# A change to a kernel

A Trainium2 kernel in raw Bass. Each change is traced through the code before it is run; then its result is given, and at the end why.

## The inputs

From the reference program:

~~~python
kernel_name = 'mk_gnn_preln_d4_gnn_r8_6fb394'
~~~

The reference program's inputs, by name, type and shape:

~~~text
x: float32 [6250, 96]
src: int32 [200000]
dst: int32 [200000]
edge_attr_32: float32 [200000, 32]
L0_gnn_W1_l: float32 [96, 96]
L0_gnn_b1: float32 [96]
L0_gnn_W1_r: float32 [96, 96]
L0_gnn_W2_l: float32 [96, 96]
L0_gnn_b2: float32 [96]
L0_gnn_W2_r: float32 [96, 96]
L1_gnn_W_self: float32 [96, 96]
L1_gnn_W_neigh: float32 [96, 96]
L1_gnn_b: float32 [96]
L2_gnn_W1_msg: float32 [96, 96]
L2_gnn_W1_edge: float32 [32, 96]
L2_gnn_W1_root: float32 [96, 96]
L2_gnn_b1: float32 [96]
L2_gnn_W2_msg: float32 [96, 96]
L2_gnn_W2_edge: float32 [32, 96]
L2_gnn_W2_root: float32 [96, 96]
L2_gnn_b2: float32 [96]
L3_gnn_W1: float32 [96, 96]
L3_gnn_b1: float32 [96]
L3_gnn_W2: float32 [96, 96]
L3_gnn_b2: float32 [96]
L3_gnn_gn1_w: float32 [96]
L3_gnn_gn1_b: float32 [96]
L3_gnn_gn1_a: float32 [96]
L3_gnn_gn2_w: float32 [96]
L3_gnn_gn2_b: float32 [96]
L3_gnn_gn2_a: float32 [96]
~~~

## The kernel

This version passes the check below. Parts that the changes do not touch are left out, as marked.

~~~python
from contextlib import ExitStack
import concourse.bass as bass
from concourse import mybir
P = 128
N, E, D, DE = 6250, 200000, 96, 32
TILES = -(-N // P)
NPAD = TILES * P
GROUP = 7
GROUPS = TILES // GROUP
HALF = 16
STEP = 2 * HALF
STEPS = -(-E // (P * STEP))
SLOTS = STEPS * STEP
TAIL = E - (P - 1) * SLOTS
MAIN, REST = 112, 15
QUAD = P // DE
BIG = 3.4028235e38
PAD_NODE = 8191
SRC_BITS = 13
WIN = 8
WINDOWS = NPAD // WIN
ROW = 32
ROWS = P * SLOTS // ROW
WIN_TILES = 3
WIN_ROWS = WIN_TILES * P // ROW
WIN_GROUP = 112
WIN_GROUPS = WINDOWS // WIN_GROUP
WIN_BLOCKS = TILES // WIN_GROUPS
QUARTER = 4
HOT_ROWS = QUARTER * WIN_TILES
CELLS = WIN * TILES
MAX_COUNT = 16.0
A_BUFS = 4
PARTS = 3
EPS = 1e-5
WEIGHTS = ["L0_gnn_W1_l", "L0_gnn_W1_r", "L0_gnn_W2_l", "L0_gnn_W2_r", "L1_gnn_W_self",
           "L1_gnn_W_neigh", "L2_gnn_W1_msg", "L2_gnn_W1_root", "L2_gnn_W2_msg",
           "L2_gnn_W2_root", "L3_gnn_W1", "L3_gnn_W2"]
BIASES = {"L0_gnn_W1_l": "L0_gnn_b1", "L0_gnn_W2_l": "L0_gnn_b2", "L1_gnn_W_self": "L1_gnn_b",
          "L2_gnn_W1_root": "L2_gnn_b1", "L2_gnn_W2_root": "L2_gnn_b2",
          "L3_gnn_W1": "L3_gnn_b1", "L3_gnn_W2": "L3_gnn_b2"}
NORMS = ["L3_gnn_gn1_w", "L3_gnn_gn1_b", "L3_gnn_gn1_a", "L3_gnn_gn2_w", "L3_gnn_gn2_b",
         "L3_gnn_gn2_a"]
STAGES = [
# ... lines 45 to 53 left out
    ("norm",),
    ("project", [("h", "L2_gnn_W1_msg")], "copy", "agg"),
    ("edges", "agg", "max", "some"),
    ("project", [("h", "L2_gnn_W1_root")], "leaky", "h2"),
    ("project", [("h2", "L2_gnn_W2_msg")], "copy", "agg"),
    ("edges", "agg", "max", "some"),
    ("project", [("h2", "L2_gnn_W2_root")], "leaky_add", "x"),
    ("norm",),
    ("edges", "h", "sum", "some"),
    ("project", [("agg", "L3_gnn_W1")], "copy", "agg2"),
    ("graphnorm", 0, "h", "h2"),
    ("edges", "h2", "sum", "some"),
    ("project", [("agg", "L3_gnn_W2")], "copy", "agg2"),
    ("graphnorm", 1, "h2", "x"),
]
def numbered():
    seen = {}
    for i, s in enumerate(STAGES):
        yield i, seen.get(s[0], 0), s
        seen[s[0]] = seen.get(s[0], 0) + 1
PASSES = [s for s in STAGES if s[0] == "edges"]
LOADS = 2 + len(WEIGHTS) + len(BIASES) + 2 * QUAD + len(NORMS)
class Chain:
    def __init__(self, engine, sem):
        self.engine, self.sem, self.n, self.reg, self.per = engine, sem, 0, None, 0
    def __call__(self, ins):
        self.n += 1
        ins.then_inc(self.sem, 1)
        self.engine.wait_ge(self.sem, self.n if self.reg is None else self.reg * self.per + self.n)
    def enter(self, reg, per, first=0):
        self.reg, self.per, self.at, self.first = reg, per, self.n, first
        self.n -= first * per
    def leave(self, trips):
        assert self.n == self.at + self.per - self.first * self.per
        self.n, self.reg = self.at + self.per * trips, None
def place(k):
    how = PASSES[k][2]
    return how, sum(s[2] == how for s in PASSES[:k])
def build(nc, a, out):
    f32, bf16, i32, f8 = mybir.dt.float32, mybir.dt.bfloat16, mybir.dt.int32, mybir.dt.float8e4
    ALU = mybir.AluOpType
    ACT = mybir.ActivationFunctionType
    AX = mybir.AxisListType
    with ExitStack() as ctx:
        def sb(name, shape, dt=f32):
            return ctx.enter_context(nc.sbuf_tensor(name, shape, dt))
        def sem(name):
            return ctx.enter_context(nc.semaphore(name))
        table = nc.dram_tensor("table", (NPAD, D), f32, kind="Internal").ap()
        running = nc.dram_tensor("running", (P * SLOTS, D), f32, kind="Internal").ap()
        keys = nc.dram_tensor("keys", (ROWS, ROW), i32, kind="Internal").ap()
        sample_rows = nc.dram_tensor("sample_rows", (P, SLOTS // ROW), f32, kind="Internal").ap()
        starts = nc.dram_tensor("starts", (NPAD + 1,), f32, kind="Internal").ap()
        adjacency = nc.dram_tensor("adjacency", (TILES, P, TILES * P // 2), bf16, kind="Internal").ap()
        edge_tail = nc.dram_tensor("edge_tail", (SLOTS, DE), f32, kind="Internal").ap()
        x = sb("x_sb", [P, TILES, D])
        h = sb("h_sb", [P, TILES, D])
        h2 = sb("h2_sb", [P, TILES, D])
        agg = sb("agg_sb", [P, TILES, D])
        tmp = sb("tmp_sb", [P, TILES, D])
        node_tile = {"x": x, "h": h, "h2": h2, "agg": agg, "agg2": tmp}
        src = sb("src_sb", [P, SLOTS + STEP], i32)
        dst_f = sb("dst_f", [P, SLOTS])
        keep = sb("keep", [P, SLOTS])
        idx_stage = sb("idx_stage", [P, 2, HALF], i32)
        keep_stage = sb("keep_stage", [P, 2, HALF])
        edge_buf = sb("edge_buf", [P, 2 * HALF * (2 * D + DE)])
        msg = edge_buf[:, 0:2 * HALF * D].rearrange("p (b s f) -> p b s f", b=2, f=D)
        run = edge_buf[:, 2 * HALF * D:4 * HALF * D].rearrange("p (b s f) -> p b s f", b=2, f=D)
        ea = edge_buf[:, 4 * HALF * D:].rearrange("p (b s f) -> p b s f", b=2, f=DE)
        parts = edge_buf[:, 0:TILES * PARTS * D // 2].bitcast(bf16).rearrange("p (t k f) -> p t k f", k=PARTS, f=D)
        a_buf = sb("a_buf", [P, A_BUFS, TILES, P], f8)
        part_sum = sb("part_sum", [P, 2, D])
        eaT = sb("eaT", [P, 2, HALF // QUAD, P])
        fix_row = sb("fix_row", [P, D])
        fixed = sb("fixed", [P, D])
        chainT = sb("chainT", [D, P + 1])
        ident = sb("ident", [P, P])
        ones = sb("ones", [P, P])
        over = sb("over", [P, 4 * TILES])
        neg_max = sb("neg_max", [P, 1])
        bad = sb("bad", [P, 2])
        ok_i = sb("ok_i", [P, 1], i32)
        edges_i = sb("edges_i", [1, 1], i32)
        win_i = sb("win_i", [WIN_GROUP, WIN_GROUPS], i32)
        v_w = sb("v_w", [WIN_GROUP, WIN_GROUPS])
        v_n = sb("v_n", [P, TILES])
        node_i = sb("node_i", [P, TILES], i32)
        samples = sb("samples", [P, TILES])
        firsts = sb("firsts", [P, P])
        find_w = [sb(f"find_w{i}", [WIN_GROUP, WIN_GROUPS]) for i in range(2)]
        find_n = [sb(f"find_n{i}", [P, TILES]) for i in range(2)]
        idx_w = sb("idx_w", [WIN_GROUP, WIN_GROUPS], i32)
        idx_n = sb("idx_n", [P, TILES], i32)
        need_w = sb("need_w", [WIN_GROUP, WIN_GROUPS])
        base_w = sb("base_w", [WIN_GROUP, WIN_GROUPS])
        ramp = sb("ramp", [WIN_GROUP, WIN_GROUPS, WIN_ROWS], i32)
        ramp_f = sb("ramp_f", [WIN_GROUP, WIN_GROUPS, WIN_ROWS])
        rows_w = sb("rows_w", [WIN_GROUP, WIN_GROUPS, WIN_ROWS], i32)
        cols = sb("cols", [P, 2, HOT_ROWS * P // (WIN * QUARTER), 2], mybir.dt.int16)
        start_n = sb("start_n", [P, TILES])
        iota_c = sb("iota_c", [P, CELLS], mybir.dt.int16)
        def inside(tile, at, shape, dt):
            n = 1
            for v in shape[1:]:
                n *= v
            size = {f32: 4, i32: 4, bf16: 2, f8: 1}[dt]
            assert at * 4 + n * size <= TILES * D * 4 and n * size % 4 == 0
            v = tile[:, :, :].rearrange("p t f -> p (t f)")[0:shape[0], at:at + n * size // 4]
            v = v if dt == f32 else v.bitcast(dt)
            names = "abcd"[:len(shape) - 1]
            if len(names) == 1:
                return v
            return v.rearrange(f"p ({' '.join(names)}) -> p {' '.join(names)}",
                               **{c: m for c, m in zip(names, shape[1:])})
        part_i = inside(agg, 0, [P, SLOTS], i32)
        key_i = inside(h2, 0, [P, SLOTS], i32)
        near_w = inside(agg, SLOTS, [WIN_GROUP, WIN_GROUPS, P], f32)
        samples_w = inside(agg, SLOTS + WIN_GROUPS * P, [WIN_GROUP, WIN_GROUPS, SLOTS // ROW], f32)
        keys_w = inside(agg, 2 * SLOTS, [WIN_GROUP, WIN_GROUPS, ROW], i32)
        near_n = inside(tmp, SLOTS, [P, TILES, P], bf16)
        samples_n = inside(x, 0, [P, TILES, SLOTS // ROW], f32)
        keys_n = inside(x, TILES * TILES, [P, TILES, ROW], i32)
        a_stage = inside(h, 0, [P, TILES, P], f8)
        win_keys = inside(h, SLOTS, [WIN_GROUP, 2, WIN_TILES * P], i32)
        win_tmp = inside(h, SLOTS + 2 * WIN_TILES * P, [WIN_GROUP, 2, WIN_TILES * P], i32)
        decoded = inside(h, SLOTS + 4 * WIN_TILES * P, [WIN_GROUP, 2, 2, WIN_TILES * P], f32)
        colsT = inside(h2, 0, [P, 2, WINDOWS // QUARTER, WIN_TILES, QUARTER], f32)
        cell_hot = inside(tmp, 0, [P, 2, HOT_ROWS, CELLS], bf16)
        low_hot = inside(agg, 0, [P, 2, HOT_ROWS, P], bf16)
        junk = inside(agg, HOT_ROWS * P, [P, 2, QUARTER * CELLS], f32)
        count = sb("count", [P, TILES])
        end_i = sb("end_i", [P, TILES], i32)
        some = sb("some", [P, TILES])
        mean_scale = sb("mean_scale", [P, TILES])
        stat = sb("stat", [P, 2, TILES])
        prev_i = sb("prev_i", [P, 1], i32)
        col = sb("col", [P, 8])
        first_i = sb("first_i", [P, 1], i32)
        start_i = sb("start_i", [P, 1], i32)
        wide = sb("wide", [P, D])
        crossT = sb("crossT", [D, P])
        w_all = sb("w_all", [D + 1, len(WEIGHTS), D])
        w_edge = sb("w_edge", [P, 2, QUAD, D])
        norm_p = sb("norm_p", [P, len(NORMS), D])
        node_stage = sb("node_stage", [P, 2, GROUP, D])
        nodeT = sb("nodeT", [D + 1, 2, GROUP, P])
        g_sum = sb("g_sum", [P, D])
        g_a = sb("g_a", [P, D])
        g_b = sb("g_b", [P, D])
        g_c = sb("g_c", [P, D])
        ps = ctx.enter_context(nc.psum_tensor("ps", [P, 8, 512], f32))
# ... lines 206 to 210 left out
        ps_edge = ps[:, 2:6, 0:QUAD * D]
        ps_dec = ps[:, 0:2 * WIN_TILES, CELLS:CELLS + WIN_GROUP].rearrange("p (v k) n -> p v k n", v=2)
        ps_cells = ps[:, :, 0:CELLS].rearrange("p (b w) c -> p b w c", b=2)
        ps_bad = ps[:, 7, 0:1]
# ... lines 215 to 220 left out
        loaded = sem("loaded")
# ... lines 222 to 240 left out
        def edge_set(name, passes):
            return dict(
# ... lines 243 to 246 left out
                scanned=[sem(f"{name}_scanned{i}") for i in range(2)],
                stored=[sem(f"{name}_stored{i}") for i in range(2)],
                lastT_ready=sem(f"{name}_lastT_ready"),
                chain_ready=sem(f"{name}_chain_ready"),
# ... lines 251 to 275 left out
        build_hot = sem("build_hot")
        cells_ready = sem("cells_ready")
        cells_copied = sem("cells_copied")
        block_stored = sem("block_stored")
        stage_free = sem("stage_free")
        bad_ready = sem("bad_ready")
        bad_summed = sem("bad_summed")
        ok_ready = sem("ok_ready")
        dense_steps = sem("dense_steps")
        parts_ready = sem("parts_ready")
        a_loaded = [sem(f"a_loaded{i}") for i in range(A_BUFS)]
        a_used = [sem(f"a_used{i}") for i in range(A_BUFS)]
        acc_used = sem("acc_used")
        out_stored = sem("out_stored")
        marks = sem("marks")
        EDGE_PARTS = [(0, MAIN), (MAIN, P - 1), (P - 1, P)]
        def by_tile(v):
            return v.rearrange("(t p) f -> p t f", p=P)
        running_rows = running.rearrange("(p s) f -> p (s f)", p=P)
        dst_i = tmp[:, :, :].bitcast(i32).rearrange("p t f -> p (t f)")[:, 0:SLOTS]
        scratch = h[:, :, :].rearrange("p t f -> p (t f)")[:, 0:SLOTS]
        valid, prev_f, join, full, cross, first_n, first_f, start_f = (col[:, i:i + 1] for i in range(8))
        LAST = TILES - 1
        LAST_N = N - LAST * P
        block = ctx.enter_context(nc.Block())
        @block.sync
        def _(sp):
            def load_edges(to, v, done):
                for p0, p1 in EDGE_PARTS:
                    part = v[p0 * SLOTS:min(p1 * SLOTS, E)]
                    w = part.shape[0] // (p1 - p0)
                    sp.dma_start(to[p0:p1, 0:w], part.rearrange("(p s) -> p s", s=w)).then_inc(done, 16)
            def store_running(r, hf, q, n):
                sp.wait_ge(q["scanned"][hf], r + STEPS * n + 2)
                sp.dma_start(running_rows[:, bass.ds(r * (STEP * D) + hf * HALF * D, HALF * D)],
                             run[:, hf, :, :].rearrange("p s f -> p (s f)")).then_inc(q["stored"][hf], 16)
            def load_attributes(r, hf):
                at = bass.ds(r * (STEP * DE) + hf * HALF * DE, HALF * DE)
                for p0, p1 in EDGE_PARTS:
                    v = a["edge_attr_32"][p0 * SLOTS:p1 * SLOTS, :] if p1 < P else edge_tail
                    sp.dma_start(ea[p0:p1, hf, :, :].rearrange("p s f -> p (s f)"),
                                 v.rearrange("(p s) f -> p (s f)", s=SLOTS)[:, at]).then_inc(ea_loaded[hf], 16)
            sp.sem_inc(stage_free, 1)
            sp.wait_ge(zeroed, 1)
            for i, q in enumerate(sets.values()):
                for hf in range(2):
                    sp.dma_start(running_rows[:, (2 * i + hf) * HALF * D:(2 * i + hf + 1) * HALF * D],
                                 run[:, hf, :, :].rearrange("p s f -> p (s f)")).then_inc(q["stored"][hf], 16)
            load_edges(dst_i, a["dst"], dst_loaded)
            with nc.allow_non_contiguous_dma(reason="one word for each partition"):
                sp.dma_start(prev_i[1:P, :], a["dst"][SLOTS - 1:(P - 1) * SLOTS:SLOTS].unsqueeze(1)
                             ).then_inc(dst_loaded, 16)
            load_edges(src, a["src"], src_loaded)
            sp.wait_ge(keys_made, 1)
            sp.dma_start(keys.rearrange("(p r) c -> p (r c)", p=P), key_i).then_inc(keys_stored, 16)
            sp.dma_start(sample_rows, samples[:, :]).then_inc(keys_stored, 16)
            sp.dma_start(edge_tail[0:TAIL, :], a["edge_attr_32"][E - TAIL:E, :]).then_inc(loaded, 16)
            sp.dma_start(edge_tail[TAIL:SLOTS, :].rearrange("(p q) f -> p (q f)", p=64),
                         run[0:64, :, :, :].rearrange("p a s f -> p (a s f)")[:, 0:(SLOTS - TAIL) * DE // 64]
                         ).then_inc(loaded, 16)
            for i, name in enumerate(WEIGHTS):
                sp.dma_start(w_all[0:D, i, :], a[name]).then_inc(loaded, 16)
                if name in BIASES:
                    sp.dma_start(w_all[D:D + 1, i, :], a[BIASES[name]].unsqueeze(0)).then_inc(loaded, 16)
            for i, name in enumerate(("L2_gnn_W1_edge", "L2_gnn_W2_edge")):
                for q in range(QUAD):
                    sp.dma_start(w_edge[q * DE:(q + 1) * DE, i, q, :], a[name]).then_inc(loaded, 16)
            for i, name in enumerate(NORMS):
                sp.dma_start(norm_p[:, i, :], a[name].unsqueeze(0).to_broadcast([P, D])).then_inc(loaded, 16)
            def store_blocks(first, end):
                with sp.Fori(first, end) as r:
                    sp.wait_ge(cells_copied, r * 4 + 4 + 2)
                    sp.sem_inc(marks, 1)
                    sp.dma_start(adjacency[bass.ds(r, 1), :, :].rearrange("a p n -> (a p) n"),
                                 a_stage.rearrange("p t n -> p (t n)").bitcast(bf16)).then_inc(block_stored, 16)
                    sp.wait_ge(block_stored, r * 16 + 16)
                    sp.sem_inc(stage_free, 1)
            store_blocks(0, 6 * WIN_BLOCKS)
            sp.wait_ge(starts_made, 1)
            with nc.allow_non_contiguous_dma(reason="single words: one for each node"):
                sp.dma_start(starts[1:NPAD + 1].rearrange("(t p) -> p t", p=P), find_n[1][:, :]
                             ).then_inc(starts_stored, 16)
                sp.dma_start(starts[0:1].unsqueeze(0), keep[0:1, 0:1]).then_inc(starts_stored, 16)
                sp.wait_ge(starts_stored, 32)
                sp.dma_start(start_n[:, :], starts[0:NPAD].rearrange("(t p) -> p t", p=P)).then_inc(starts_loaded, 16)
            store_blocks(6 * WIN_BLOCKS, TILES)
            sp.wait_ge(ok_ready, 1)
            dense = sp.value_load(ok_i[0:1, 0:1], min_val=0, max_val=1)
            for i, k, stage in numbered():
                if stage[0] != "edges":
                    continue
                how, n = place(k)
                q = sets[how]
                if how == "sum":
                    with sp.If(dense):
                        with sp.Fori(0, GROUPS) as r:
                            for b in range(GROUP):
                                uses = len(range(b % A_BUFS, GROUP, A_BUFS))
                                sp.wait_ge(a_used[b % A_BUFS], r * uses + uses * GROUPS * n + b // A_BUFS + 1)
                                sp.dma_start(a_buf[:, b % A_BUFS, :, :].rearrange("p t n -> p (t n)").bitcast(bf16),
                                             adjacency[bass.ds(r * GROUP + b, 1), :, :].rearrange("a p n -> (a p) n")
                                             ).then_inc(a_loaded[b % A_BUFS], 16)
                    with sp.Else():
                        sp.wait_ge(stage_done, i)
                        sp.dma_start(by_tile(table), node_tile[stage[1]][:, :, :]).then_inc(q["table_stored"], 16)
                        with sp.Fori(0, STEPS) as r:
                            for hf in range(2):
                                store_running(r, hf, q, n)
                else:
                    sp.wait_ge(stage_done, i)
                    sp.dma_start(by_tile(table), node_tile[stage[1]][:, :, :]).then_inc(q["table_stored"], 16)
                    for hf in range(2):
                        load_attributes(0, hf)
                    with sp.Fori(0, STEPS - 1) as r:
                        for hf in range(2):
                            store_running(r, hf, q, n)
# ... lines 392 to 400 left out
        def _(pool):
# ... lines 402 to 405 left out
            pool.iota(iota_c[:, :], pattern=[[1, CELLS]], base=0, channel_multiplier=0)
            pool.iota(win_i[:, :], pattern=[[WIN_GROUP, WIN_GROUPS]], base=0, channel_multiplier=1)
            pool.iota(ramp[:, :, :], pattern=[[0, WIN_GROUPS], [1, WIN_ROWS]], base=0, channel_multiplier=0)
            pool.iota(node_i[:, :], pattern=[[P, TILES]], base=1, channel_multiplier=1)
            pool.iota(start_i[:, :], pattern=[[0, 1]], base=0, channel_multiplier=SLOTS).then_inc(ready, 1)
            def gather(to, frm, idx, done):
                pool.indirect_dma_start(to, None, frm, bass.IndirectOffsetOnAxis(ap=idx, axis=0)
                                        ).then_inc(done, 16)
            pool.wait_ge(keys_stored, 32)
            for i, (to, frm, idx) in enumerate(((samples_w, sample_rows, idx_w), (keys_w, keys, idx_w))):
                pool.wait_ge(find_ready, i + 1)
                for g in range(WIN_GROUPS):
                    gather(to[:, g, :], frm, idx[:, g:g + 1], found[i])
            pool.wait_ge(rows_ready, 1)
            for g in range(WIN_GROUPS):
                if g >= 2:
                    pool.wait_ge(decoded_ready, g - 1)
                for row in range(WIN_ROWS):
                    gather(win_keys[:, g % 2, row * ROW:(row + 1) * ROW], keys, rows_w[:, g, row:row + 1],
                           win_gathered[g % 2])
            for i, (to, frm) in enumerate(((samples_n, sample_rows), (keys_n, keys))):
                pool.wait_ge(find_ready, i + 3)
                for t in range(TILES):
                    gather(to[:, t, :], frm, idx_n[:, t:t + 1], found[i + 2])
            pool.wait_ge(nodes_found, 1)
            pool.dma_start(x[:, 0:LAST, :], by_tile(a["x"][0:LAST * P, :])).then_inc(x_loaded, 16)
            pool.dma_start(x[0:LAST_N, LAST, :], a["x"][LAST * P:N, :]).then_inc(x_loaded, 16)
            def edge_pass(q, n):
                with pool.Fori(0, STEPS) as r:
                    for hf in range(2):
                        pool.wait_ge(q["table_stored"], 16 * (n + 1))
                        pool.wait_ge(q["idx_ready"][hf], r + (STEPS + 1) * n + 1)
                        pool.wait_ge(q["scanned"][hf], r + STEPS * n + 1)
                        pool.sem_inc(marks, 1)
                        for s in range(HALF):
                            gather(msg[:, hf, s, :], table, idx_stage[:, hf, s:s + 1], q["gathered"][n][hf])
                for hf in range(2):
                    pool.wait_ge(q["stored"][hf], 16 * STEPS * (n + 1) + 16)
                gather(fix_row[:, :], running, first_i[:, :], q["row_gathered"])
                pool.wait_ge(q["row_fixed"], n + 1)
                pool.indirect_dma_start(running, bass.IndirectOffsetOnAxis(ap=first_i[:, :], axis=0),
                                        fixed[:, :], None).then_inc(q["row_stored"], 16)
                pool.wait_ge(q["row_stored"], 16 * (n + 1))
                for t in range(TILES):
                    gather(agg[:, t, :], running, end_i[:, t:t + 1], q["agg_gathered"])
            pool.wait_ge(ok_ready, 1)
            dense = pool.value_load(ok_i[0:1, 0:1], min_val=0, max_val=1)
            for i, k, stage in numbered():
                if stage[0] != "edges":
                    continue
                how, n = place(k)
                if how == "max":
                    edge_pass(sets[how], n)
                else:
                    with pool.If(1 - dense):
                        edge_pass(sets[how], n)
        @block.scalar
        def _(act):
            for s in (lhs_ready, *eaT_ready):
                act.sem_inc(s, 1)
            act.sem_inc(cells_copied, 2)
            def copy_keys(g):
                act.wait_ge(dec_turned, g + 1)
                at = slice(g * WIN_GROUP // QUARTER, (g + 1) * WIN_GROUP // QUARTER)
                for v in range(2):
                    act.copy(colsT[:, v, at, :, :].rearrange("p q j w -> p j q w"),
                             ps_dec[:, v, :, :].rearrange("p j (q w) -> p j q w", w=QUARTER)
                             ).then_inc(colsT_ready, 1)
            copy_keys(0)
            for g in range(WIN_GROUPS):
                if g + 1 < WIN_GROUPS:
                    copy_keys(g + 1)
                with act.Fori(g * WIN_BLOCKS, (g + 1) * WIN_BLOCKS) as r:
                    act.wait_ge(stage_free, r + 1)
                    for c in range(4):
                        cells = ps_cells[:, c % 2, :, :]
                        act.wait_ge(cells_ready, r * 4 + c + 3)
                        act.activation(junk[:, c % 2, :].rearrange("p (w c) -> p w c", c=CELLS), cells, ACT.Relu,
                                       bias=neg_max[:, :], accum_out=over[:, bass.ds(r * 4 + c, 1)])
                        act.copy(a_stage[:, :, c * 32:(c + 1) * 32].rearrange("p t (w d) -> p w d t", d=WIN),
                                 cells.rearrange("p w (d t) -> p w d t", t=TILES), saturate=False
                                 ).then_inc(cells_copied, 1)
            roots = 0
            for i, k, stage in numbered():
                act.wait_ge(stage_done, i)
                if stage[0] in ("norm", "graphnorm"):
                    roots += 1
                    v = stat[:, 1, :] if stage[0] == "norm" else g_b[:, :]
                    act.wait_ge(std_in, roots)
                    act.activation(v, v, ACT.Sqrt).then_inc(std_out, 1)
                elif stage[0] == "project":
                    n = len(stage[1])
                    with act.Fori(0, GROUPS) as r:
                        act.wait_ge(transposed, r + GROUPS * k + 1)
                        for j, (name, _) in enumerate(stage[1]):
                            last = act.copy(node_stage[:, j, :, :],
                                            node_tile[name][:, bass.ds(r * GROUP, GROUP), :])
                        last.then_inc(staged, 1)
                        act.wait_ge(transposed, r + GROUPS * k + 2)
                        act.wait_ge(projected, r + GROUPS * k + 1)
                        for j in range(n):
                            last = act.copy(nodeT[0:D, j, :, :], ps_nodeT[j])
                        last.then_inc(lhs_ready, 1)
                elif stage[0] == "edges" and stage[2] == "max":
                    m = place(k)[1]
                    with act.Fori(0, STEPS) as r:
                        for hf in range(2):
                            act.wait_ge(ea_turned[hf], r + STEPS * m + 1)
                            act.wait_ge(edge_ready[hf], r + STEPS * m + 1)
                            act.copy(eaT[:, hf, :, :], ps_eaT[hf]).then_inc(eaT_ready[hf], 1)
        @block.tensor
        def _(pe):
            for s in (transposed, projected, *edge_ready, *a_used):
                pe.sem_inc(s, 1)
            pe.sem_inc(cells_ready, 2)
            pe.wait_ge(ready, 1)
            pe.wait_ge(zeroed, 1)
# ... lines 523 to 526 left out
            def turn_keys(g):
                pe.wait_ge(decoded_ready, g + 1)
                if g:
                    pe.wait_ge(colsT_ready, 2 * g)
                    if g >= 2:
                        pe.wait_ge(cells_copied, 4 * WIN_BLOCKS * (g - 1) + 2)
                else:
                    pe.wait_ge(crossT_copied, 1)
                for v in range(2):
                    for j in range(WIN_TILES):
                        last = pe.transpose(ps_dec[:, v, j, :], decoded[:, g % 2, v, j * P:(j + 1) * P],
                                            ident[0:WIN_GROUP, 0:WIN_GROUP])
                last.then_inc(dec_turned, 1)
            turn_keys(0)
            for g in range(WIN_GROUPS):
                if g + 1 < WIN_GROUPS:
                    turn_keys(g + 1)
                pe.wait_ge(colsT_ready, 2 * min(g + 2, WIN_GROUPS))
                with pe.Fori(g * WIN_BLOCKS, (g + 1) * WIN_BLOCKS) as r:
                    for c in range(4):
                        pe.wait_ge(build_hot, r * 4 + c + 2)
                        pe.wait_ge(cells_copied, r * 4 + c + 1)
                        for w in range(QUARTER):
                            for j in range(WIN_TILES):
                                m = j * QUARTER + w
                                last = pe.matmul(ps_cells[:, c % 2, w, :], low_hot[:, c % 2, m, :],
                                                 cell_hot[:, c % 2, m, :], start=(j == 0), stop=(j == WIN_TILES - 1))
                        last.then_inc(cells_ready, 1)
            pe.wait_ge(bad_ready, 1)
            pe.matmul(ps_bad, ones[:, :], bad[:, 0:1], start=True, stop=True).then_inc(bad_summed, 1)
            pe.wait_ge(ok_ready, 1)
            dense = pe.value_load(ok_i[0:1, 0:1], min_val=0, max_val=1)
            def dense_pass(n):
                pe.wait_ge(parts_ready, n + 1)
                with pe.Fori(0, GROUPS) as r:
                    for b in range(GROUP):
                        buf = b % A_BUFS
                        uses = len(range(buf, GROUP, A_BUFS))
                        pe.wait_ge(a_loaded[buf], r * (16 * uses) + 16 * (uses * GROUPS * n + b // A_BUFS + 1))
                        pe.wait_ge(acc_used, r * GROUP + TILES * n + b + 1)
                        pe.sem_inc(marks, 1)
                        for t in range(TILES):
                            last = pe.matmul(ps[:, b, 0:PARTS * D], a_buf[:, buf, t, :],
                                             parts[:, t, :, :].rearrange("p k f -> p (k f)"),
                                             start=(t == 0), stop=(t == TILES - 1))
                        last.then_inc(a_used[buf], 1)
            def mend(q, n):
                pe.wait_ge(q["scanned"][1], STEPS * (n + 1) + 1)
                pe.transpose(ps_lastT, run[:, 1, HALF - 1, :], ident[:, :]).then_inc(q["lastT_ready"], 1)
                pe.wait_ge(q["chain_ready"], n + 1)
                pe.transpose(ps_carry, chainT[:, 0:P], ident[0:D, 0:D]).then_inc(q["carry_ready"], 1)
            sums = 0
            for i, k, stage in numbered():
# ... lines 580 to 585 left out
                elif stage[0] == "project":
                    n = len(stage[1])
                    with pe.Fori(0, GROUPS) as r:
                        pe.wait_ge(staged, r + GROUPS * k + 1)
                        pe.wait_ge(lhs_ready, r + GROUPS * k + 1)
# ... lines 591 to 601 left out
                elif stage[0] == "edges":
                    how, m = place(k)
                    if how == "sum":
                        with pe.If(dense):
                            dense_pass(m)
                        with pe.Else():
                            mend(sets[how], m)
                    else:
                        with pe.Fori(0, STEPS) as r:
                            for hf in range(2):
                                pe.wait_ge(ea_loaded[hf], r * 48 + 48 * (STEPS * m + 1))
                                pe.wait_ge(eaT_ready[hf], r + STEPS * m + 1)
                                for g in range(HALF // QUAD):
                                    last = pe.transpose(ps_eaT[hf][:, g, :],
                                                        ea[:, hf, g * QUAD:(g + 1) * QUAD, :].rearrange("p s f -> p (s f)"),
# ... lines 617 to 619 left out
                                pe.wait_ge(edge_used, r * 2 + 2 * STEPS * m + hf + 1)
                                for g in range(HALF // QUAD):
                                    last = pe.matmul(ps_edge[:, g, :], eaT[:, hf, g, :],
                                                     w_edge[:, m, :, :].rearrange("p q f -> p (q f)"),
# ... lines 624 to 627 left out
        def _(dve):
# ... lines 629 to 631 left out
            for s in (drained, edge_used, *sets["sum"]["scanned"], *sets["max"]["scanned"]):
                dve.sem_inc(s, 1)
            dve.sem_inc(acc_used, GROUP)
            dve.sem_inc(build_hot, 1)
            def end_stage(ins, i):
                ins.then_inc(stage_done, 1)
                dve.wait_ge(stage_done, i + 1)
            def over_tiles(v):
                return v.unsqueeze(1).to_broadcast([P, TILES, D])
            def over_features(v):
                return v.unsqueeze(2).to_broadcast([P, TILES, D])
            for v, value in ((src, 0), (dst_i, PAD_NODE), (prev_i, -1), (ones, 1.0),
                             (w_edge, 0.0), (w_all[D:D + 1, :, :], 0.0), (nodeT[D:D + 1, :, :, :], 1.0),
                             (chainT[:, 0:1], 0.0), (edge_buf, 0.0), (bad, 0.0), (neg_max, -MAX_COUNT), (keep[:, 0:1], 0.0)):
                last = dve.memset(v if isinstance(v, bass.AP) else v[tuple(slice(None) for _ in v.shape)], value)
            last.then_inc(zeroed, 1)
            dve.wait_ge(zeroed, 1)
# ... lines 649 to 656 left out
            def below(near, table_row, v, rows):
                shape = [near.shape[0], near.shape[1], near.shape[2]]
                chain(dve.tensor_tensor(near, table_row, v.unsqueeze(2).to_broadcast(shape), ALU.is_lt))
                chain(dve.tensor_reduce(rows, near, AX.X, ALU.add))
            def find_partition(v, near, find):
                n, g = v.shape[0], v.shape[1]
                below(near, firsts[0:n, :].unsqueeze(1).to_broadcast([n, g, P]), v, find[0][:, :])
                chain(dve.tensor_scalar(find[0][:, :], find[0][:, :], -1.0, 0.0, ALU.add, ALU.max))
            def find_row(v, rows, find, idx):
                below(rows, rows, v, find[1][:, :])
                chain(dve.tensor_scalar(find[1][:, :], find[1][:, :], -1.0, 0.0, ALU.add, ALU.max))
                chain(dve.scalar_tensor_tensor(out=find[0][:, :], in0=find[0][:, :], scalar=float(SLOTS // ROW),
                                               in1=find[1][:, :], op0=ALU.mult, op1=ALU.add))
                dve.tensor_copy(idx[:, :], find[0][:, :]).then_inc(find_ready, 1)
            def count_below(v, rows_i, near, find):
                chain(dve.tensor_scalar(rows_i, rows_i, SRC_BITS, None, ALU.logical_shift_right))
                below(near, rows_i, v, find[1][:, :])
            chain(dve.tensor_scalar(v_w[:, :], win_i[:, :], float(WIN), None, ALU.mult))
            chain(dve.tensor_copy(v_n[:, :], node_i[:, :]))
            dve.wait_ge(firsts_turned, 1)
# ... lines 677 to 679 left out
            find_partition(v_n[:, :], near_n, find_n)
            dve.wait_ge(found[0], 16 * WIN_GROUPS)
            find_row(v_w[:, :], samples_w, find_w, idx_w)
            chain(dve.tensor_copy(ramp_f[:, :, :], ramp[:, :, :]))
            chain(dve.tensor_scalar(base_w[:, :], win_i[:, :], -float(CELLS), None, ALU.mult))
            dve.wait_ge(found[1], 16 * WIN_GROUPS)
            count_below(v_w[:, :], keys_w, near_w[:, :, 0:ROW], find_w)
            chain(dve.tensor_scalar(find_w[1][:, :], find_w[1][:, :], float(ROW), None, ALU.is_ge))
            chain(dve.tensor_tensor(find_w[0][:, :], find_w[0][:, :], find_w[1][:, :], ALU.add))
            dve.tensor_tensor(rows_w[:, :, :], ramp_f[:, :, :],
                              find_w[0][:, :].unsqueeze(2).to_broadcast([WIN_GROUP, WIN_GROUPS, WIN_ROWS]), ALU.add
                              ).then_inc(rows_ready, 1)
            dve.tensor_copy(idx_n[:, :], find_n[0][:, :]).then_inc(find_ready, 1)
# ... lines 693 to 707 left out
            def decode(g):
# ... lines 709 to 724 left out
                dve.wait_ge(decoded_ready, g + 1)
            def one_hot(to, v, c):
                n = to.shape[2]
                shape = [P, HOT_ROWS, n // 2, 2]
                return dve.tensor_tensor(
                    to.rearrange("p m (n t) -> p m n t", t=2),
                    iota_c[:, 0:n].rearrange("p (n t) -> p n t", t=2).unsqueeze(1).to_broadcast(shape),
                    cols[:, v, c * HOT_ROWS:(c + 1) * HOT_ROWS, :].unsqueeze(2).to_broadcast(shape), ALU.is_equal)
            decode(0)
            for g in range(WIN_GROUPS):
# ... lines 735 to 737 left out
                with dve.Fori(g * WIN_BLOCKS, (g + 1) * WIN_BLOCKS) as r:
# ... lines 739 to 745 left out
                    for c in range(4):
                        dve.wait_ge(cells_ready, r * 4 + c + 1)
                        one_hot(cell_hot[:, c % 2, :, :], 0, c)
                        one_hot(low_hot[:, c % 2, :, :], 1, c).then_inc(build_hot, 1)
# ... lines 750 to 769 left out
            dve.wait_ge(x_loaded, 32)
            dve.wait_ge(cells_copied, 4 * TILES + 2)
            dve.wait_ge(block_stored, 16 * TILES)
            chain(dve.tensor_reduce(bad[0:WIN_GROUP, 0:1], need_w[:, :], AX.X, ALU.max))
            chain(dve.tensor_reduce(bad[:, 1:2], over[:, :], AX.X, ALU.max))
# ... lines 775 to 781 left out
            def dense_pass(n, source, scale):
# ... lines 783 to 788 left out
                with dve.Fori(0, GROUPS) as r:
                    step.enter(r, GROUP)
                    for b in range(GROUP):
                        buf = b % A_BUFS
                        uses = len(range(buf, GROUP, A_BUFS))
                        dve.wait_ge(a_used[buf], r * uses + uses * GROUPS * n + b // A_BUFS + 2)
                        dve.wait_ge(acc_used, r * GROUP + TILES * n + b + GROUP)
                        step(dve.tensor_reduce(part_sum[:, b % 2, :],
# ... lines 797 to 803 left out
            def edge_pass(how, n, scale):
# ... lines 805 to 810 left out
                with dve.Fori(0, STEPS) as r:
                    step.enter(r, 2 * HALF)
                    for hf in range(2):
                        step(dve.tensor_copy(keep_stage[:, hf, :], keep[:, bass.ds(r * STEP + hf * HALF, HALF)]))
                        dve.wait_ge(q["gathered"][n][hf], r * (16 * HALF) + 16 * HALF)
                        dve.tensor_copy(idx_stage[:, hf, :], src[:, bass.ds(r * STEP + STEP + hf * HALF, HALF)]
                                        ).then_inc(q["idx_ready"][hf], 1)
                        if how == "max":
# ... lines 819 to 821 left out
                            dve.wait_ge(edge_used, r * 2 + 2 * STEPS * n + hf + 2)
                        dve.wait_ge(q["stored"][hf], r * 16 + 16 * STEPS * n + 16)
                        prev = run[:, 1 - hf, HALF - 1, :]
                        for s in range(HALF):
# ... lines 826 to 887 left out
                    def mask_pads():
                        chain(dve.tensor_scalar(tmp[:, LAST, :], tmp[:, LAST, :], valid, None, ALU.mult))
                    def sum_nodes(v):
                        dve.tensor_reduce(g_sum[:, :], v[:, :, :].rearrange("p t f -> p f t"), AX.X,
                                          ALU.add).then_inc(sum_in, 1)
# ... lines 893 to 936 left out
_INS = ["x", "src", "dst", "edge_attr_32", "L2_gnn_W1_edge", "L2_gnn_W2_edge"] + WEIGHTS + list(BIASES.values()) + NORMS
def kernel(**inputs):
# ... lines 939 to 943 left out
    for name in _INS:
        v = np.ascontiguousarray(inputs[name])
        arrays[f"in_{name}"] = v
        aps[name] = nc.dram_tensor(f"in_{name}", v.shape, mybir.dt.from_np(v.dtype), kind="ExternalInput").ap()
    out = nc.dram_tensor("out", (N, D), mybir.dt.float32, kind="ExternalOutput").ap()
# ... lines 949 to 952 left out
~~~

## The check

Each version is built for the chip and then run in the instruction-level simulator with its race detector on. The run must end, and the outputs must be finite and agree with the reference within bounds. A version can fail by a data race, a semaphore race, a deadlock, NaN or inf, wrong values, a read of memory that it has not written, or a refusal by the build. The simulator fills memory that was never written with NaN and refuses most reads of bytes that still belong to an earlier tile.

## Change 1, to the kernel above

~~~diff
--- before.py
+++ after.py
@@ -117,12 +117,16 @@
         keep = sb("keep", [P, SLOTS])
         idx_stage = sb("idx_stage", [P, 2, HALF], i32)
         keep_stage = sb("keep_stage", [P, 2, HALF])
-        edge_buf = sb("edge_buf", [P, 2 * HALF * (2 * D + DE)])
+        EDGE_WORDS, BLOCK_WORDS = 2 * HALF * (2 * D + DE), TILES * P // 4
+        edge_and_blocks = sb("edge_and_blocks", [P, EDGE_WORDS + A_BUFS * BLOCK_WORDS])
+        edge_buf = edge_and_blocks[:, 0:EDGE_WORDS]
         msg = edge_buf[:, 0:2 * HALF * D].rearrange("p (b s f) -> p b s f", b=2, f=D)
         run = edge_buf[:, 2 * HALF * D:4 * HALF * D].rearrange("p (b s f) -> p b s f", b=2, f=D)
         ea = edge_buf[:, 4 * HALF * D:].rearrange("p (b s f) -> p b s f", b=2, f=DE)
         parts = edge_buf[:, 0:TILES * PARTS * D // 2].bitcast(bf16).rearrange("p (t k f) -> p t k f", k=PARTS, f=D)
-        a_buf = sb("a_buf", [P, A_BUFS, TILES, P], f8)
+        a_buf = edge_and_blocks[:, EDGE_WORDS:].bitcast(f8).rearrange("p (a t n) -> p a t n", t=TILES, n=P)
+        block_stage = (edge_and_blocks[:, EDGE_WORDS + (A_BUFS - WIN_BLOCKS) * BLOCK_WORDS:].bitcast(f8)
+                       .rearrange("p (a t n) -> p a t n", t=TILES, n=P))
         part_sum = sb("part_sum", [P, 2, D])
         eaT = sb("eaT", [P, 2, HALF // QUAD, P])
         fix_row = sb("fix_row", [P, D])
@@ -174,7 +178,6 @@
         near_n = inside(tmp, SLOTS, [P, TILES, P], bf16)
         samples_n = inside(x, 0, [P, TILES, SLOTS // ROW], f32)
         keys_n = inside(x, TILES * TILES, [P, TILES, ROW], i32)
-        a_stage = inside(h, 0, [P, TILES, P], f8)
         win_keys = inside(h, SLOTS, [WIN_GROUP, 2, WIN_TILES * P], i32)
         win_tmp = inside(h, SLOTS + 2 * WIN_TILES * P, [WIN_GROUP, 2, WIN_TILES * P], i32)
         decoded = inside(h, SLOTS + 4 * WIN_TILES * P, [WIN_GROUP, 2, 2, WIN_TILES * P], f32)
@@ -315,12 +318,12 @@
                     v = a["edge_attr_32"][p0 * SLOTS:p1 * SLOTS, :] if p1 < P else edge_tail
                     sp.dma_start(ea[p0:p1, hf, :, :].rearrange("p s f -> p (s f)"),
                                  v.rearrange("(p s) f -> p (s f)", s=SLOTS)[:, at]).then_inc(ea_loaded[hf], 16)
-            sp.sem_inc(stage_free, 1)
+            sp.sem_inc(stage_free, WIN_BLOCKS)
             sp.wait_ge(zeroed, 1)
             for i, q in enumerate(sets.values()):
                 for hf in range(2):
                     sp.dma_start(running_rows[:, (2 * i + hf) * HALF * D:(2 * i + hf + 1) * HALF * D],
-                                 run[:, hf, :, :].rearrange("p s f -> p (s f)")).then_inc(q["stored"][hf], 16)
+                                 edge_buf[:, 0:HALF * D]).then_inc(q["stored"][hf], 16)
             load_edges(dst_i, a["dst"], dst_loaded)
             with nc.allow_non_contiguous_dma(reason="one word for each partition"):
                 sp.dma_start(prev_i[1:P, :], a["dst"][SLOTS - 1:(P - 1) * SLOTS:SLOTS].unsqueeze(1)
@@ -331,7 +334,7 @@
             sp.dma_start(sample_rows, samples[:, :]).then_inc(keys_stored, 16)
             sp.dma_start(edge_tail[0:TAIL, :], a["edge_attr_32"][E - TAIL:E, :]).then_inc(loaded, 16)
             sp.dma_start(edge_tail[TAIL:SLOTS, :].rearrange("(p q) f -> p (q f)", p=64),
-                         run[0:64, :, :, :].rearrange("p a s f -> p (a s f)")[:, 0:(SLOTS - TAIL) * DE // 64]
+                         edge_buf[0:64, 0:(SLOTS - TAIL) * DE // 64]
                          ).then_inc(loaded, 16)
             for i, name in enumerate(WEIGHTS):
                 sp.dma_start(w_all[0:D, i, :], a[name]).then_inc(loaded, 16)
@@ -343,14 +346,16 @@
             for i, name in enumerate(NORMS):
                 sp.dma_start(norm_p[:, i, :], a[name].unsqueeze(0).to_broadcast([P, D])).then_inc(loaded, 16)
             def store_blocks(first, end):
-                with sp.Fori(first, end) as r:
-                    sp.wait_ge(cells_copied, r * 4 + 4 + 2)
-                    sp.sem_inc(marks, 1)
-                    sp.dma_start(adjacency[bass.ds(r, 1), :, :].rearrange("a p n -> (a p) n"),
-                                 a_stage.rearrange("p t n -> p (t n)").bitcast(bf16)).then_inc(block_stored, 16)
-                    sp.wait_ge(block_stored, r * 16 + 16)
-                    sp.sem_inc(stage_free, 1)
-            store_blocks(0, 6 * WIN_BLOCKS)
+                with sp.Fori(first, end) as g:
+                    for i in range(WIN_BLOCKS):
+                        sp.wait_ge(cells_copied, g * (4 * WIN_BLOCKS) + 4 * i + 4 + 2)
+                        sp.sem_inc(marks, 1)
+                        sp.dma_start(adjacency[bass.ds(g * WIN_BLOCKS + i, 1), :, :].rearrange("a p n -> (a p) n"),
+                                     block_stage[:, i, :, :].rearrange("p t n -> p (t n)").bitcast(bf16)
+                                     ).then_inc(block_stored, 16)
+                        sp.wait_ge(block_stored, g * (16 * WIN_BLOCKS) + 16 * i + 16)
+                        sp.sem_inc(stage_free, 1)
+            store_blocks(0, 6)
             sp.wait_ge(starts_made, 1)
             with nc.allow_non_contiguous_dma(reason="single words: one for each node"):
                 sp.dma_start(starts[1:NPAD + 1].rearrange("(t p) -> p t", p=P), find_n[1][:, :]
@@ -358,7 +363,7 @@
                 sp.dma_start(starts[0:1].unsqueeze(0), keep[0:1, 0:1]).then_inc(starts_stored, 16)
                 sp.wait_ge(starts_stored, 32)
                 sp.dma_start(start_n[:, :], starts[0:NPAD].rearrange("(t p) -> p t", p=P)).then_inc(starts_loaded, 16)
-            store_blocks(6 * WIN_BLOCKS, TILES)
+            store_blocks(6, WIN_GROUPS)
             sp.wait_ge(ok_ready, 1)
             dense = sp.value_load(ok_i[0:1, 0:1], min_val=0, max_val=1)
             for i, k, stage in numbered():
@@ -466,25 +471,28 @@
             act.sem_inc(cells_copied, 2)
             def copy_keys(g):
                 act.wait_ge(dec_turned, g + 1)
-                at = slice(g * WIN_GROUP // QUARTER, (g + 1) * WIN_GROUP // QUARTER)
                 for v in range(2):
+                    at = bass.ds(g * (WIN_GROUP // QUARTER), WIN_GROUP // QUARTER)
                     act.copy(colsT[:, v, at, :, :].rearrange("p q j w -> p j q w"),
                              ps_dec[:, v, :, :].rearrange("p j (q w) -> p j q w", w=QUARTER)
                              ).then_inc(colsT_ready, 1)
-            copy_keys(0)
-            for g in range(WIN_GROUPS):
-                if g + 1 < WIN_GROUPS:
-                    copy_keys(g + 1)
-                with act.Fori(g * WIN_BLOCKS, (g + 1) * WIN_BLOCKS) as r:
-                    act.wait_ge(stage_free, r + 1)
+            def copy_blocks(g):
+                for i in range(WIN_BLOCKS):
+                    act.wait_ge(stage_free, g * WIN_BLOCKS + i + 1)
                     for c in range(4):
                         cells = ps_cells[:, c % 2, :, :]
-                        act.wait_ge(cells_ready, r * 4 + c + 3)
+                        act.wait_ge(cells_ready, g * (4 * WIN_BLOCKS) + 4 * i + c + 3)
                         act.activation(junk[:, c % 2, :].rearrange("p (w c) -> p w c", c=CELLS), cells, ACT.Relu,
-                                       bias=neg_max[:, :], accum_out=over[:, bass.ds(r * 4 + c, 1)])
-                        act.copy(a_stage[:, :, c * 32:(c + 1) * 32].rearrange("p t (w d) -> p w d t", d=WIN),
+                                       bias=neg_max[:, :],
+                                       accum_out=over[:, bass.ds(g * (4 * WIN_BLOCKS) + 4 * i + c, 1)])
+                        act.copy(block_stage[:, i, :, c * 32:(c + 1) * 32].rearrange("p t (w d) -> p w d t", d=WIN),
                                  cells.rearrange("p w (d t) -> p w d t", t=TILES), saturate=False
                                  ).then_inc(cells_copied, 1)
+            copy_keys(0)
+            with act.Fori(0, WIN_GROUPS - 1) as g:
+                copy_keys(g + 1)
+                copy_blocks(g)
+            copy_blocks(WIN_GROUPS - 1)
             roots = 0
             for i, k, stage in numbered():
                 act.wait_ge(stage_done, i)
~~~

### Trace

1. The hunks in order.
 - Allocation: `edge_buf` and `a_buf` become views of one tensor `edge_and_blocks`; a new view `block_stage` is added.
 - `a_stage` in `h` goes.
 - SP seeds `stage_free` with `WIN_BLOCKS`. The four priming stores read `edge_buf[:, 0:HALF * D]`.
 - The zero fill of `edge_tail` reads `edge_buf[0:64, ...]`.
 - `store_blocks` loops over groups, with `i` unrolled; its calls become (0, 6) and (6, 7).
 - ACT: `copy_keys` takes a `bass.ds`, `copy_blocks` is new, and a `Fori(0, 6)` plus a last call replace the Python loop.

2. Sizes. TILES = 49, SLOTS = 1568, STEPS = 49, WIN_GROUPS = 7, WIN_BLOCKS = 7. EDGE_WORDS = 32 * 224 = 7168 and BLOCK_WORDS = 49 * 128 / 4 = 1568. The tensor has 7168 + 6272 = 13440 words, 53760 bytes. Before: 28672 + 25088 = 53760 bytes. Growth is nil.

3. Views. `a_buf` starts at word 7168 and has 6272 words, 25088 fp8 bytes, so a = 4. `block_stage` starts at 7168 - 3 * 1568 = 2464 and has 10976 words, so a = 7. `parts` ends at word 7056, inside `edge_buf`. Both fp8 views start on whole words, so the later bitcast to bf16 is aligned; the removed `a_stage` had the same f32 to fp8 to bf16 chain. The memset list handles an AP through `isinstance(v, bass.AP)`, so `edge_buf` as a view is still zeroed over 0..7167.

4. Which bytes does `block_stage` take from others? Words 2464..3071 are msg, 3072..6143 run, 6144..7167 ea, and 7168..13439 `a_buf`. The DVE memset of `edge_buf` comes first. ACT's first write waits for `cells_ready` >= 3, which needs a PE matmul, and PE waits on `zeroed`. The write over zeroed bytes is ordered.

5. Do the zero sources survive? The priming stores read words 0..1535. The tail fill reads (1568 - 864) * 32 / 64 = 352 words. Both end below 2464, so the block writes cannot touch them. Destination and source of a priming store are both [128, 1536]; the tail view is 64 by 352 on both sides.

6. The priming reads moved from run to msg half 0. Can a later writer of words 0..1535 meet them unordered? The max passes are the two of L2, matching the two slots of `w_edge`, so a sum pass comes first. In the dense branch its writer of these bytes is the one that fills `parts`, words 0..7055. That span also held the old source, 3072..6143, so whatever orders `parts` after all four reads must already sit ahead of it, unless it sits between tiles of the fill. Those lines are partly left out. In the sparse branch the first writer is Pool's `gather(msg[:, hf, s, :], ...)`, waiting on `table_stored`, `idx_ready` and `scanned`; the DVE wait on `stored` comes after `gathered`. No wait printed ahead of the first such gather is on the priming stores' own count, so I leave this as a residual risk if the sparse branch runs.

7. Does any pass need run to be zero at its start? `prev` at r = 0, hf = 0 is `run[:, 1, HALF - 1, :]`. Unless a left-out line clears it, a second pass of either kind finds the previous pass's last row there, and a dense sum pass leaves bf16 parts there before max begins. The value must therefore be masked or cleared already. Could stale block bytes be NaN as f32? Counts up to 16 are fp8 bytes of at most 0x58, so the f32 exponent field never becomes all ones. A multiply by 0 stays finite.

8. `stage_free`, with b = 7g + i. ACT waits for b + 1; SP's value is 7 + blocks stored. For b = 0..6 the seed suffices. For b = 7 the wait is 8, so block 0 is stored, the last user of slot 0. For b = 24 (g = 3, i = 3) it is 25, so 18 blocks, 0..17, are stored; slot 3 last held block 17. For b = 48 it is 49, so 42 blocks, 0..41, are stored; slot 6 last held 41. SP is the only incrementer, and it increments after `block_stored` reaches 16b + 16, the full count that the Trainium skill's DMA page requires for landed data.

9. SP waits. `cells_copied` >= 28g + 4i + 6 is 4b + 6: b = 0 gives 6 (seed 2 plus four copies), b = 48 gives 198 = 2 + 196. Each DMA has all four column slices, c * 32 for 49 tiles, hence all 6272 bytes per partition. `marks` still gets 49 increments. The two ranges cover b = 0..41 and 42..48, with the starts stores between them as before.

10. Could SP's pause on `starts_made` now cause a cycle? It stands after block 41, the old place. ACT formerly stopped at block 43 until SP resumed; now blocks 42..48 need only blocks 35..41 stored. The dependency is weaker, so no cycle is added.

11. ACT order. Old: keys 0, keys 1, blocks 0, keys 2, blocks 1, ..., keys 6, blocks 5, blocks 6. New: keys 0, then g = 0..5 runs keys g+1 and blocks g, then blocks 6. It is the same sequence. `dec_turned` waits are 1, then 2..7. PE issues `turn_keys(g + 1)` ahead of its group and waits for `colsT_ready` 2 * min(g + 2, 7), so ACT's `ps_dec` reads stay apart from the cell matmuls in the same banks.

12. Indices in ACT. `cells_ready` is waited at 28g + 4i + c + 3: 3 first, 198 last, against PE's 2 + 196. The `over` column runs 0..195. `colsT` starts at (g+1) * 28, from 28 to 168, ending at 196 = WINDOWS / QUARTER. The copy output keeps partition plus 3 by 28 by 4; the block copy keeps partition plus 4 by 8 by 49. With Python g = 0 or 6, `bass.ds` gets integers, as `load_attributes(0, hf)` already does.

13. Is the ACT loop legal to build? Register offsets on ACT operands already occur in `over[:, bass.ds(...)]` and `node_tile[name][:, bass.ds(...)]`. The body now has about 37 register waits and 30 register offsets. Existing bodies with many register waits (DVE, 32 steps per trip) are smaller, so this is mild build risk with no printed limit.

14. Hand-over to the stages. DVE waits `cells_copied` >= 198 and `block_stored` >= 784, and SP and PE wait on `ok_ready`. The `a_buf` loads, the `parts` fill and the `ea` loads all follow the last write and last read of `block_stage`. In `h`, the first 1568 words merely lose a user; `win_keys` starts at word 1568 as before.

15. Weighing. Sizes, slots, counts and order agree at the first, middle and last trips. The riskiest new access is ACT's write of `block_stage` slots over run and `a_buf`; it is closed by `cells_ready` behind PE's wait on `zeroed` and by the disjoint words of step 5 for the first writes, by `act.wait_ge(stage_free, g * WIN_BLOCKS + i + 1)` for the reuse of a slot, and by DVE's `block_stored` wait on the other side. Left over are the moved priming source in the sparse branch and the size of the ACT loop body. The forecast is a pass.

Verdict before the run: it passes the check (chance of passing: 85 in 100).

### Result

The version passed the check.

## Why change 1 passed

A near version failed with a data race:

~~~text
RaceCondition: Single-core race (core 0)
WRITE(edge_and_blocks) without proper synchronization with prior op READ(edge_and_blocks) that updates loaded to 32, but this WRITE only waited on loaded >= 0. The prior op is SDMA packets on HWDGE queue of SP (qSPDynamicHW) engines 0,1,2,3,4,5,6,7,8,9,10,11,12,13,14,15 (#14 on engine 0).
Prior Instruction I-69 :  SP DMACopy out=[dt.float32@edge_tail_set+27648:[[352, 64], [1, 352]]] in=[dt.float32@edge_and_blocks_set+3072:[[13440, 64], [1, 352]]] queue=qSPDynamicHW mode=Copy oob_is_err=True cce_op=AluOpType.bypass single_packet=False ant_dge_precooked=False  update:S[loaded]+=16
[cut]
~~~

From that version to this one (the hunks that bear on the fault; one other is left out):

~~~diff
--- before.py
+++ after.py
@@ -324,5 +324,5 @@
                 for hf in range(2):
                     sp.dma_start(running_rows[:, (2 * i + hf) * HALF * D:(2 * i + hf + 1) * HALF * D],
-                                 run[:, hf, :, :].rearrange("p s f -> p (s f)")).then_inc(q["stored"][hf], 16)
+                                 edge_buf[:, 0:HALF * D]).then_inc(q["stored"][hf], 16)
             load_edges(dst_i, a["dst"], dst_loaded)
             with nc.allow_non_contiguous_dma(reason="one word for each partition"):
@@ -335,5 +335,5 @@
             sp.dma_start(edge_tail[0:TAIL, :], a["edge_attr_32"][E - TAIL:E, :]).then_inc(loaded, 16)
             sp.dma_start(edge_tail[TAIL:SLOTS, :].rearrange("(p q) f -> p (q f)", p=64),
-                         run[0:64, :, :, :].rearrange("p a s f -> p (a s f)")[:, 0:(SLOTS - TAIL) * DE // 64]
+                         edge_buf[0:64, 0:(SLOTS - TAIL) * DE // 64]
                          ).then_inc(loaded, 16)
             for i, name in enumerate(WEIGHTS):
~~~

The weak place is the new overlap. `block_stage` slot 0 covers words 2464..4031 of `edge_and_blocks`, and SP seeds `stage_free` with `WIN_BLOCKS`, so ACT's first seven block writes need no finished store and no wait on `loaded`.

In the near version the tail fill read `run[0:64, ...]`: words 3072..3423, all inside slot 0. The message shows exactly this read (`in=...+3072:[[13440, 64], [1, 352]]`, I-69) and a write that "only waited on loaded >= 0". The writer is cut off; likely it is ACT's copy into slot 0.

The passing version reads `edge_buf[0:64, 0:(SLOTS - TAIL) * DE // 64]`, words 0..351. The four priming stores read words 0..1535. Both end below 2464, so no block write meets them.

The deciding rule comes from the message: an engine's write must be ordered after the completion of an earlier DMA read of its bytes, for instance by a wait for that DMA's semaphore count. The DMA skill page agrees: only the full completion count shows that a DMA is done, and completion is not FIFO per issuing engine.

In the kernel before the change the tail fill also read `run`, but `a_stage` lay in `h`, so block copies never touched those bytes.

On a chip. No chip run of this version is shown, and a pass in the simulator leaves that open.

The trace in hindsight. The forecast was right. Step 5 decided it, with step 8 for slot reuse; recounting gives the same 352 words and the same waits.

Step 13 is false in one part. Its "about 37 register waits" is close (the count is 36: 1 + 7 + 28), but its claim that the DVE bodies "are smaller" fails when register waits are counted: 32 steps plus the printed `gathered`, `stored` and `edge_used` waits make at least 38 for max, if `step` is a `Chain` like `chain`.

Steps 6 and 7 rested on left-out lines: the order of the `parts` fill, and the masking or clearing of `prev`. The pass settles the build doubt of step 13 and the order on the branch that ran. Which branch that was is not printed, so step 6's doubt stays open for the other one, not run.

To carry over. When a staging buffer is laid over a region that served as a source of zeros, list every DMA still reading that region and compare its word range with each slot, since the first seeded slot writes need not wait for any of those reads.
